# A change to a kernel

A Trainium2 kernel in raw Bass. Each change is traced through the code before it is run; then its result is given, and at the end why.

## The inputs

From the reference program:

~~~python
kernel_name = 'mk_decoder_preln_d1_seqx_r4_3c2e36'
~~~

The reference program's inputs, by name, type and shape:

~~~text
x: float32 [8, 256, 512]
ctx_2048: float32 [8, 256, 512]
mask_BxSx4224_bf0: bool [8, 256, 1056]
L0_attn_w_qkv: float32 [512, 1536]
L0_attn_w_out: float32 [512, 512]
L0_xattn_wq: float32 [512, 512]
L0_xattn_wk: float32 [512, 512]
L0_xattn_wv: float32 [512, 512]
L0_xattn_wo: float32 [512, 512]
L0_ffn_wg: float32 [512, 8]
L0_ffn_W: float32 [8, 512, 512]
L0_ffn_b: float32 [8, 512]
~~~

## The kernel

This version passes the check below. Parts that the changes do not touch are left out, as marked.

~~~python
import math
from contextlib import ExitStack
import concourse.bass as bass
from concourse import mybir
F32 = mybir.dt.float32
F32R = mybir.dt.float32r
BF16 = mybir.dt.bfloat16
F16 = mybir.dt.float16
I32 = mybir.dt.int32
U32 = mybir.dt.uint32
ALU = mybir.AluOpType
ACT = mybir.ActivationFunctionType
AX = mybir.AxisListType
P = 128
B, S, D = 8, 256, 512
# ... lines 16 to 21 left out
E = 8
# ... lines 23 to 48 left out
def self_attention(nc, ident, x, w_qkv, w_out, x1, xin, xr, xn, x1_out, x1_last_out, stage, stage_in, next_weights,
# ... lines 50 to 53 left out
    with ExitStack() as cx:
# ... lines 55 to 216 left out
        def _(sp):
# ... lines 218 to 269 left out
            with sp.Fori(2, B - 2) as n:
# ... lines 271 to 278 left out
        def _(pool):
# ... lines 280 to 356 left out
            with pool.Fori(1, B - 2) as n:
# ... lines 358 to 364 left out
        def _(act):
# ... lines 366 to 430 left out
            with act.Fori(1, B - 2) as n:
# ... lines 432 to 437 left out
        def _(pe):
# ... lines 439 to 542 left out
            with pe.Fori(1, B - 1) as n:
# ... lines 544 to 549 left out
        def _(dve):
# ... lines 551 to 643 left out
            with dve.Fori(1, B - 2) as n:
# ... lines 645 to 649 left out
class Routing:
    SLOTS_OF = B * S
    ROWS = E * SLOTS_OF + (E + 3) * P
    STEPS = 9
    def __init__(self, nc, cx):
        sb = lambda n, s, d=F32: cx.enter_context(nc.sbuf_tensor("r_" + n, s, d))
        sem = lambda n: cx.enter_context(nc.semaphore("r_" + n))
        self.table = nc.dram_tensor("slots", [self.ROWS, 2], I32).ap()
# ... lines 658 to 662 left out
        self.before, self.ones = sb("before", [P, P], BF16), sb("ones", [P, P], BF16)
        self.next_i, self.next = sb("next_i", [P, E], I32), sb("next", [P, E])
        self.place, self.slot, self.slot_i = sb("place", [P, TB, E]), sb("slot", [P, TB]), sb("slot_i", [P, TB], U32)
        self.entry = sb("entry", [P, TB, 2], I32)
        self.token = sb("token", [P, TB])
        self.ranks_ps = cx.enter_context(nc.psum_tensor("r_ranks", [P, TB + 1, E], F32))
        self.consts, self.token_done, self.entries_in = sem("consts"), sem("token_done"), sem("entries_in")
        self.step, self.diff_done, self.ex_done = sem("step"), sem("diff_done"), sem("ex_done")
        self.onehot_done, self.gate_done = sem("onehot_done"), sem("gate_done")
        self.ranks_done, self.slot_done = sem("ranks_done"), sem("slot_done")
    CONSTS = 8
    def constants(self, nc, pool):
        nc.gpsimd.memset(self.before[:], 1.0).then_inc(self.consts, 1)
        nc.gpsimd.memset(self.ones[:], 1.0).then_inc(self.consts, 1)
        nc.gpsimd.iota(self.rank_i[:], pattern=[[-1, E]], base=E, channel_multiplier=0).then_inc(self.consts, 1)
        nc.gpsimd.iota(self.next_i[:], pattern=[[self.SLOTS_OF, E]], base=0, channel_multiplier=0).then_inc(self.consts, 1)
        nc.gpsimd.iota(self.entry[:, :, 0], pattern=[[P, TB]], base=0, channel_multiplier=1).then_inc(self.token_done, 1)
        pool.wait_ge(self.consts, 4)
        pool.wait_ge(self.token_done, 1)
        nc.gpsimd.tensor_copy(self.rank[:], self.rank_i[:]).then_inc(self.consts, 1)
        nc.gpsimd.tensor_copy(self.next[:], self.next_i[:]).then_inc(self.consts, 1)
        nc.gpsimd.tensor_copy(self.token[:], self.entry[:, :, 0]).then_inc(self.consts, 1)
        nc.gpsimd.affine_select(out=self.before[:], in_=self.before[:], compare_op=ALU.is_gt, fill=0.0, base=0,
                                pattern=[[1, P]], channel_multiplier=-1).then_inc(self.consts, 1)
    def choose(self, nc, dve, n):
        done = n * self.STEPS
        over_e = lambda t: free_ap(t, 0, [[1, TB], [0, E]])
        nc.vector.tensor_reduce(self.lmax[:], self.logits[:], AX.X, ALU.max).then_inc(self.step, 1)
        dve.wait_ge(self.step, done + 1)
        nc.vector.tensor_tensor(self.diff[:], self.logits[:], over_e(self.lmax[:]), ALU.subtract).then_inc(self.diff_done, 1)
        nc.vector.tensor_tensor(self.eq[:], self.logits[:], over_e(self.lmax[:]), ALU.is_equal).then_inc(self.step, 1)
        dve.wait_ge(self.step, done + 2)
        nc.vector.tensor_tensor(self.eq[:], self.eq[:], free_ap(self.rank[:], 0, [[0, TB], [1, E]]), ALU.mult)\
            .then_inc(self.step, 1)
        dve.wait_ge(self.step, done + 3)
        nc.vector.tensor_reduce(self.best[:], self.eq[:], AX.X, ALU.max).then_inc(self.step, 1)
        dve.wait_ge(self.step, done + 4)
        nc.vector.tensor_tensor(self.onehot[:], self.eq[:], over_e(self.best[:]), ALU.is_equal).then_inc(self.onehot_done, 1)
        dve.wait_ge(self.ex_done, n + 1)
        nc.vector.tensor_reduce(self.gsum[:], self.ex[:], AX.X, ALU.add).then_inc(self.step, 1)
        dve.wait_ge(self.step, done + 5)
        dve.wait_ge(self.token_done, n + 1)
        nc.vector.reciprocal(self.entry[:, :, 1].bitcast(F32), self.gsum[:]).then_inc(self.gate_done, 1)
    def exponentials(self, nc, act, n):
        act.wait_ge(self.diff_done, n + 1)
        nc.scalar.activation(self.ex[:], self.diff[:], ACT.Exp).then_inc(self.ex_done, 1)
    def count(self, nc, pe, n):
        pe.wait_ge(self.onehot_done, n + 1)
        out, oh = self.ranks_ps, self.onehot
        nc.tensor.matmul(out[:, 0, :], self.before[:], oh[:, 0, :], start=True, stop=True)
        for t in range(TB):
            nc.tensor.matmul(out[:, t + 1, :], self.ones[:], oh[:, 0, :], start=True, stop=False)
            m = nc.tensor.matmul(out[:, t + 1, :], (self.before if t + 1 < TB else self.ones)[:], oh[:, 1, :],
                                 start=False, stop=True)
        m.then_inc(self.ranks_done, 1)
    assert TB == 2
    def place_tokens(self, nc, dve, n):
        done = n * self.STEPS
        dve.wait_ge(self.ranks_done, n + 1)
        nc.vector.tensor_tensor(self.place[:], self.ranks_ps[:, 0:TB, :], free_ap(self.next[:], 0, [[0, TB], [1, E]]),
                                ALU.add).then_inc(self.step, 1)
        dve.wait_ge(self.step, done + 6)
        nc.vector.tensor_tensor(self.place[:], self.place[:], self.onehot[:], ALU.mult).then_inc(self.step, 1)
        nc.vector.tensor_tensor(self.next[:], self.next[:], self.ranks_ps[:, TB, :], ALU.add).then_inc(self.step, 1)
        dve.wait_ge(self.step, done + 8)
        nc.vector.tensor_reduce(self.slot[:], self.place[:], AX.X, ALU.add).then_inc(self.step, 1)
        dve.wait_ge(self.step, done + 9)
        nc.vector.tensor_copy(self.slot_i[:], self.slot[:]).then_inc(self.slot_done, 1)
    def store_entries(self, nc, pool, tick, n):
        pool.wait_ge(self.gate_done, n + 1)
        pool.wait_ge(self.slot_done, n + 1)
        pool.sem_inc(tick, 1)
        for t in range(TB):
            pool.indirect_dma_start(self.table, bass.IndirectOffsetOnAxis(ap=self.slot_i[:, t:t + 1], axis=0),
                                    self.entry[:, t, :], None).then_inc(self.entries_in, 16)
    def next_tokens(self, nc, pool, tick, n):
        pool.wait_ge(self.entries_in, (n + 1) * 16 * TB)
        pool.sem_inc(tick, 1)
        nc.gpsimd.tensor_scalar(self.token[:], self.token[:], float(S), None, ALU.add).then_inc(self.consts, 1)
        pool.wait_ge(self.consts, n + self.CONSTS + 1)
        pool.sem_inc(tick, 1)
        nc.gpsimd.tensor_copy(self.entry[:, :, 0], self.token[:]).then_inc(self.token_done, 1)
class Blocks:
    COUNT = NT + E - 1
    AHEAD = 4
    RX = 6
    KNOWN = -(-((B - 1) * S - E * (P - 1)) // P)
    REST = COUNT + AHEAD - KNOWN
    CONSTS = 9
    def __init__(self, nc, cx, x2n, stage):
        sb = lambda n, s, d=F32: cx.enter_context(nc.sbuf_tensor("k_" + n, s, d))
        sem = lambda n: cx.enter_context(nc.semaphore("k_" + n))
        self.x2n, self.stage = x2n, stage
        columns = self.COUNT + self.AHEAD
        self.upto = sb("upto", [P, E, E])
        self.full_i, self.full = sb("full_i", [P, NT], I32), sb("full", [P, NT])
        self.block_i, self.block_no = sb("block_i", [P, columns], I32), sb("block_no", [P, columns])
        self.first_i, self.first = sb("first_i", [P, E], I32), sb("first", [P, E])
        self.number, self.over = sb("number", [P, E]), sb("over", [P, E, NT])
        self.blocks, self.cum, self.end = sb("blocks", [P, E]), sb("cum", [P, E, E]), sb("end", [P, E])
        self.reach, self.known = sb("reach", [P, 1 + E]), sb("known", [P, E])
        self.skip, self.more, self.base = sb("skip", [P, E - 1]), sb("more", [P, E - 1]), sb("base", [P, self.REST])
        self.past, self.at = sb("past", [P, self.REST, E]), sb("at", [P, self.REST, E - 1])
        self.at_sum, self.owner = sb("at_sum", [P, self.REST]), sb("owner", [P, self.REST])
        self.at_i, self.owner_i = sb("at_i", [P, columns], I32), sb("owner_i", [P, columns], I32)
        self.tab, self.gather_no = sb("tab", [P, columns, 2], I32), sb("gather_no", [P, self.RX, 1], U32)
        self.consts, self.step = sem("consts"), sem("step")
        self.known_done, self.at_done, self.owner_done = sem("known_done"), sem("at_done"), sem("owner_done")
        self.tab_in, self.rows_in = ([sem(f"{n}{i}") for i in range(self.RX)] for n in ("tab_in", "rows_in"))
        self.first_no_done = sem("first_no_done")
        self.steps = 0
    def constants(self, nc, pool):
        columns = self.COUNT + self.AHEAD
        nc.gpsimd.memset(self.upto[:], 1.0).then_inc(self.consts, 1)
        nc.gpsimd.memset(self.reach[:], 0.0).then_inc(self.consts, 1)
        nc.gpsimd.iota(self.full_i[:], pattern=[[P, NT]], base=0, channel_multiplier=0).then_inc(self.consts, 1)
        nc.gpsimd.iota(self.block_i[:], pattern=[[1, columns]], base=0, channel_multiplier=0).then_inc(self.consts, 1)
        nc.gpsimd.iota(self.first_i[:], pattern=[[Routing.SLOTS_OF, E]], base=0, channel_multiplier=0)\
            .then_inc(self.consts, 1)
        pool.wait_ge(self.consts, 5)
        nc.gpsimd.affine_select(out=self.upto[:], in_=self.upto[:], compare_op=ALU.is_ge, fill=0.0, base=0,
                                pattern=[[1, E], [-1, E]], channel_multiplier=0).then_inc(self.consts, 1)
        nc.gpsimd.tensor_copy(self.full[:], self.full_i[:]).then_inc(self.consts, 1)
        nc.gpsimd.tensor_copy(self.block_no[:], self.block_i[:]).then_inc(self.consts, 1)
        nc.gpsimd.tensor_copy(self.first[:], self.first_i[:]).then_inc(self.consts, 1)
    def then(self, dve, instruction):
        self.steps += 1
        instruction.then_inc(self.step, 1)
        dve.wait_ge(self.step, self.steps)
    def counts(self, nc, dve, less):
        then = lambda instruction: self.then(dve, instruction)
        then(nc.vector.tensor_tensor(self.over[:], free_ap(self.number[:], 0, [[1, E], [0, NT]]),
                                     free_ap(self.full[:], 0, [[0, E], [1, NT]]), ALU.is_gt))
        then(nc.vector.tensor_reduce(self.blocks[:], self.over[:], AX.X, ALU.add))
        if less is not None:
            then(nc.vector.tensor_tensor(self.blocks[:], self.blocks[:], less, ALU.subtract))
        then(nc.vector.tensor_tensor(self.cum[:], self.upto[:], free_ap(self.blocks[:], 0, [[0, E], [1, E]]), ALU.mult))
        then(nc.vector.tensor_reduce(self.end[:], self.cum[:], AX.X, ALU.add))
    def positions(self, nc, dve, end, base, at_i, owner_i, at_done, owner_done):
        then = lambda instruction: self.then(dve, instruction)
        n = at_i.shape[-1]
        past, at, at_sum, owner = self.past[:, 0:n, :], self.at[:, 0:n, :], self.at_sum[:, 0:n], self.owner[:, 0:n]
        then(nc.vector.tensor_tensor(past, free_ap(end, 0, [[0, n], [1, E]]), free_ap(self.block_no[:], 0, [[1, n], [0, E]]),
                                     ALU.is_le))
        then(nc.vector.tensor_tensor(at, past[:, :, 0:E - 1], free_ap(self.skip[:], 0, [[0, n], [1, E - 1]]), ALU.mult))
        then(nc.vector.tensor_reduce(at_sum, at, AX.X, ALU.add))
        if base is None:
            m = nc.vector.scalar_tensor_tensor(at_i, self.block_no[:, 0:n], float(P), at_sum, ALU.mult, ALU.add)
        else:
            m = nc.vector.tensor_tensor(at_i, base, at_sum, ALU.add)
        m.then_inc(at_done, 1)
        then(nc.vector.tensor_reduce(owner, past, AX.X, ALU.add))
        nc.vector.tensor_scalar(owner_i, owner, float(E - 1), None, ALU.min).then_inc(owner_done, 1)
    def known_blocks(self, nc, dve, routing):
        then = lambda instruction: self.then(dve, instruction)
        dve.wait_ge(self.consts, self.CONSTS)
        then(nc.vector.scalar_tensor_tensor(self.number[:], routing.next[:], float(1 - P), self.first[:], ALU.add,
                                            ALU.subtract))
        self.counts(nc, dve, None)
        then(nc.vector.tensor_scalar(self.reach[:, 1:], self.end[:], float(self.KNOWN), None, ALU.min))
        then(nc.vector.tensor_tensor(self.known[:], self.reach[:, 1:], self.reach[:, 0:E], ALU.subtract))
        then(nc.vector.tensor_scalar(self.skip[:], self.known[:, 0:E - 1], -float(P), float(Routing.SLOTS_OF), ALU.mult,
                                     ALU.add))
        self.positions(nc, dve, self.reach[:, 1:], None, self.at_i[:, 0:self.KNOWN], self.owner_i[:, 0:self.KNOWN],
                       self.known_done, self.known_done)
        then(nc.vector.tensor_tensor(self.more[:], self.known[:, 1:], self.known[:, 0:E - 1], ALU.subtract))
        then(nc.vector.tensor_scalar(self.more[:], self.more[:], float(P), float(Routing.SLOTS_OF), ALU.mult, ALU.add))
        then(nc.vector.tensor_scalar(self.base[:], self.block_no[:, 0:self.REST], self.known[:, 0:1], float(P), ALU.add,
                                     ALU.mult))
    def other_blocks(self, nc, dve, routing):
        then = lambda instruction: self.then(dve, instruction)
        then(nc.vector.tensor_tensor(self.number[:], routing.next[:], self.first[:], ALU.subtract))
        self.counts(nc, dve, self.known[:])
        then(nc.vector.scalar_tensor_tensor(self.skip[:], self.blocks[:, 0:E - 1], -float(P), self.more[:], ALU.mult, ALU.add))
        self.positions(nc, dve, self.end[:], self.base[:], self.at_i[:, self.KNOWN:], self.owner_i[:, self.KNOWN:],
                       self.at_done, self.owner_done)
    def number_of(self, i, k):
        return i * self.RX + k
    def turn(self, i, k):
        return i + k // self.RX
    def entries(self, sp, table, i, k):
        m = self.number_of(i, k)
        if k >= self.RX:
            sp.wait_ge(self.tab_in[k % self.RX], 16 * self.turn(i, k))
        row = sp.value_load(self.at_i[0:1, m:m + 1] if isinstance(m, int) else self.at_i[0:1, bass.ds(m, 1)],
                            min_val=0, max_val=Routing.ROWS - P)
        place = self.tab[:, m, :] if isinstance(m, int) else self.tab[:, bass.ds(m, 1), :].rearrange("p o c -> p (o c)")
        sp.dma_start(place, table[bass.ds(row, P), :]).then_inc(self.tab_in[k % self.RX], 16)
    def rows(self, k, columns):
        place, part = divmod(k % self.RX, self.RX // STAGED)
        first_column = part * 2 * D
        return self.stage[place][:].rearrange("p c n -> p (c n)")[:, first_column + columns.start:
                                                                  first_column + columns.stop]
    def gather(self, pool, tick, k):
        pool.sem_inc(tick, 1)
        pool.indirect_dma_start(self.rows(k, slice(0, 2 * D)), None, self.x2n,
                                bass.IndirectOffsetOnAxis(ap=self.gather_no[:, k % self.RX, :], axis=0),
                                bounds_check=B * S - 1, oob_is_err=False).then_inc(self.rows_in[k % self.RX], 16)
    def first_gather(self, nc, pool, tick, experts, k):
        if k % (self.RX // STAGED) == 0:
            experts.wait_split(pool, E - STAGED + k // (self.RX // STAGED))
# ... lines 864 to 889 left out
    def low(self, engine, e, pieces=range(DC)):
# ... lines 891 to 901 left out
def cross_attention(nc, ident, routing, blocks, x1, x1_out, x1_last_out, ctx, ctx_t, wo, wg,
# ... lines 903 to 907 left out
    with ExitStack() as cx:
# ... lines 909 to 924 left out
        assert KC == DC and KEYS == D and 2 * S == D
        xt3 = flat.rearrange("p (c n) -> p c n", c=DC)
        unused = flat[:, 0:Routing.ROWS // P * 2].bitcast(I32).rearrange("p (k c) -> p k c", c=2)
        assert Routing.ROWS % P == 0
# ... lines 929 to 972 left out
        def _(sp):
# ... lines 974 to 1013 left out
            with sp.Fori(1, B - 2) as n:
# ... lines 1015 to 1019 left out
            for k in range(Blocks.KNOWN):
                blocks.entries(sp, routing.table, 0, k)
        @block.gpsimd
        def _(pool):
# ... lines 1024 to 1033 left out
            nc.gpsimd.iota(unused[:, :, 0], pattern=[[1, Routing.ROWS // P]], base=B * S,
                           channel_multiplier=Routing.ROWS // P).then_inc(unused_done, 1)
# ... lines 1036 to 1044 left out
            with pool.Fori(1, B - 2) as n:
# ... lines 1046 to 1066 left out
        def _(act):
# ... lines 1068 to 1096 left out
            with act.Fori(1, B - 1) as n:
# ... lines 1098 to 1106 left out
        def _(pe):
# ... lines 1108 to 1121 left out
            def job(j, n):
# ... lines 1123 to 1174 left out
                else:
                    if i == 0:
                        pe.wait_ge(job_ev, ev_at("Y1", n))
                    if i == 0 and isinstance(n, int) and n == 0:
                        pe.wait_ge(wg_in, 16)
                        pe.wait_ge(routing.consts, Routing.CONSTS)
# ... lines 1181 to 1189 left out
            with pe.Fori(1, B - 1) as n:
# ... lines 1191 to 1195 left out
        def _(dve):
# ... lines 1197 to 1208 left out
                                            ALU.subtract, ALU.mult).then_inc(ready, 1)
            def ln2_stats(k):
                dve.wait_ge(x_in, (k - 1) * 16)
                dve.sem_inc(tick, 1)
                norm_stats(0, k - 2, xin, ln_dve)
            def ln2_apply(k):
                dve.wait_ge(ln_rstd, k - 1)
                norm_apply(0, xn, xin, xn_ready)
            def lo_part(j, n):
                dve.wait_ge(job_hi, hi_at(j, n))
                hi, lo, src = parts_of(j, n)
                nc.vector.tensor_tensor(lo, src, hi.bitcast(F32), ALU.subtract).then_inc(job_ev, 1)
            def ctx_lo(k):
                dve.wait_ge(c_hi, k)
                nc.vector.tensor_tensor(v_lo[:, 0:TB, :], cin[:], v_hi[:, 0:TB, :].bitcast(F32),
                                        ALU.subtract).then_inc(c_split, 1)
            def ctx_t_lo(k):
                dve.wait_ge(ct_hi, k)
                nc.vector.tensor_tensor(kt_lo[:, :, 0:S], cin_t[:], kt_hi[:, :, 0:S].bitcast(F32),
                                        ALU.subtract).then_inc(ct_split, 1)
            def batch(n):
                for j in order(n):
                    if j[0] == "s":
                        q = int(j[1])
                        dve.wait_ge(job_done, done_at(j, n))
                        dve.sem_inc(tick, 1)
                        nc.vector.tensor_reduce(smax[:, q:q + 1], bank(j, n)[:, :], AX.X, ALU.max).then_inc(max_done, 1)
                        dve.wait_ge(max_done, n * TB + q + 1)
                        nc.vector.tensor_scalar(nmax[:, q:q + 1], smax[:, q:q + 1], -scale, None, ALU.mult)\
                            .then_inc(mx_done, 1)
                    elif j[0] == "y":
                        i = int(j[1])
                        if i == 0:
                            dve.wait_ge(xr_in, 16 * (n + 1))
                            wait(dve, x2_out, 16 * n)
                            dve.wait_ge(rinv_done, n + 1)
                        dve.wait_ge(job_done, done_at(j, n))
                        nc.vector.scalar_tensor_tensor(x2_sb[:, i, :], bank(j, n)[:, :], rinv[:, i:i + 1], xr[:, i, :],
                                                       ALU.mult, ALU.add).then_inc(job_ev, 1)
                    elif j[0] == "Y":
                        dve.wait_ge(job_done, done_at(j, n))
                        nc.vector.tensor_copy(xt3[:, :, int(j[1]) * P:(int(j[1]) + 1) * P],
                                              bank(j, n)[:, :].rearrange("p (c n) -> p c n", c=DC)).then_inc(job_ev, 1)
                    elif j[0] == "l":
                        dve.wait_ge(job_done, done_at(j, n))
                        nc.vector.tensor_copy(routing.logits[:, int(j[1]), :], bank(j, n)[:, 0:E]).then_inc(job_ev, 1)
                    else:
                        lo_part(j, n)
                    if j == route_after(n) and has_routing(n):
                        dve.wait_ge(job_ev, ev_at("l1", n - 1))
                        dve.sem_inc(tick, 1)
                        routing.choose(nc, dve, n - 1)
                    if j == ("k1" if order(n) is ORDER else "o3") and has_routing(n):
                        routing.place_tokens(nc, dve, n - 1)
                    if j == "s1" and order(n) is ORDER:
                        ctx_t_lo(n + 1)
                    if j == "o3" and order(n) is ORDER:
                        ctx_lo(n + 1)
                    if order(n) is LAST and j in LOWS:
                        experts.low(nc.vector, *LOWS[j])
                    if order(n) is LAST and j == "o3":
                        blocks.known_blocks(nc, dve, routing)
                    if j == "p1":
                        nc.vector.reciprocal(rinv[:], rsum[:]).then_inc(rinv_done, 1)
                    if j == "y1":
                        dve.wait_ge(job_ev, ev_at("y1", n))
                        dve.sem_inc(tick, 1)
                        norm_stats(1, n, x2_sb, ln3_dve)
                    if j == ("k2" if order(n) is ORDER else "y1"):
                        wait(dve, xn3_out, 16 * n)
                        dve.wait_ge(ln3_rstd, n + 1)
                        norm_apply(1, xn3_sb, x2_sb, xn3_ready)
                    if j in ("p1", "o1") and (not isinstance(n, int) or n < B - 2):
                        (ln2_stats if j == "p1" else ln2_apply)(n + 2)
            batch(0)
            dve.wait_ge(routing.consts, Routing.CONSTS)
            with dve.Fori(1, B - 2) as n:
                batch(n)
            batch(B - 2)
            experts.low(nc.vector, 0)
            batch(B - 1)
def mixture_of_experts(nc, ident, routing, blocks, x2n_out, bias_sb, bias_in, out, experts):
# ... lines 1291 to 1296 stand in the diff
    assert (BLOCKS - FIRST) % RX == 0 and RX % YB == 0 and FIRST > YB and RX > BEHIND
    assert FIRST <= KNOWN < FIRST + RX - 1 and KNOWN >= AHEAD
    assert STAGED * DC * D == RX * 2 * D and RX % STAGED == 0
    assert E * Routing.SLOTS_OF + (BLOCKS + AHEAD - N // P) * P <= Routing.ROWS
    with ExitStack() as cx:
        sb = lambda n, s, d=F32: cx.enter_context(nc.sbuf_tensor("c_" + n, s, d))
        sem = lambda n: cx.enter_context(nc.semaphore("c_" + n))
        wt_hi, wt_lo = experts.hi, experts.lo
        xt_hi, xt_lo = sb("xt_hi", [P, 2, D], F32R), sb("xt_lo", [P, 2, D], F32R)
        y_sb = sb("y_sb", [P, YB, D])
        tab, tab_in, rows_in, rows = blocks.tab, blocks.tab_in, blocks.rows_in, blocks.rows
        owner_i, gather_no = blocks.owner_i, blocks.gather_no
        number_of, turn = blocks.number_of, blocks.turn
        scatter_no = sb("scatter_no", [P, RX, 1], U32)
        ring = [cx.enter_context(nc.psum_tensor(f"c_bank{i}", [P, D], F32)) for i in range(RING)]
        t_ps, y_ps = ring[0:2], ring[2:4]
        out_done = [sem(f"out_done{i}") for i in range(RX)]
        tick_pool, tick_act = sem("tick_pool"), sem("tick_act")
        gather_no_done, scatter_no_done = sem("gather_no_done"), sem("scatter_no_done")
        t_done, xt_hi_done, xt_done = sem("t_done"), sem("xt_hi_done"), sem("xt_done")
        y_done, bias_done, fin_done = sem("y_done"), sem("bias_done"), sem("fin_done")
        block = cx.enter_context(nc.Block())
        def blocks_loop(engine, step):
            for k in range(FIRST):
                step(0, k)
            with engine.Fori(0, (BLOCKS - FIRST) // RX) as i:
                for k in range(FIRST, FIRST + RX):
                    step(i, k)
        def column(t, i, k, c):
            return t[:, k, c:c + 1] if isinstance(i, int) else t[:, bass.ds(i * RX + k, 1), c]
        @block.sync
        def _(sp):
            sp.wait_ge(routing.entries_in, 16 * NT)
            sp.wait_ge(blocks.at_done, 1)
            alone = RX + (BLOCKS + AHEAD) % RX
            for k in range(KNOWN, alone):
                blocks.entries(sp, routing.table, 0, k)
            with sp.Fori(0, (BLOCKS + AHEAD - alone) // RX) as i:
                for k in range(alone, alone + RX):
                    blocks.entries(sp, routing.table, i, k)
        @block.gpsimd
        def _(pool):
            for k in range(2, AHEAD):
                blocks.first_gather(nc, pool, tick_pool, experts, k)
            routing.store_entries(nc, pool, tick_pool, B - 1)
            def gather(i, k):
                m = number_of(i, k)
                if isinstance(i, int) and k % (RX // STAGED) == 0:
                    experts.wait_split(pool, E - STAGED + k // (RX // STAGED))
                if k == KNOWN:
                    for stored in x2n_out:
                        pool.wait_ge(stored, 16 * B)
                pool.wait_ge(gather_no_done, m + 1 - AHEAD)
                blocks.gather(pool, tick_pool, k)
            def scatter(i, k):
                m = number_of(i, k)
                pool.wait_ge(fin_done, m + 1)
                pool.wait_ge(scatter_no_done, m + 1)
                pool.sem_inc(tick_pool, 1)
                pool.indirect_dma_start(out, bass.IndirectOffsetOnAxis(ap=scatter_no[:, k % RX, :], axis=0),
                                        y_sb[:, k % YB, :], None, bounds_check=N - 1, oob_is_err=False)\
                    .then_inc(out_done[k % RX], 16)
            def step(i, k):
                if k >= AHEAD:
                    gather(i, k)
                if k >= BEHIND:
                    scatter(i, k - BEHIND)
            blocks_loop(pool, step)
            for m in range(BLOCKS - BEHIND, BLOCKS):
                scatter(0, m)
            for k in range(BLOCKS - RX, BLOCKS):
                pool.wait_ge(out_done[k % RX], 16 * (turn(0, k) + 1))
        @block.scalar
        def _(act):
            routing.exponentials(nc, act, B - 1)
            def gather_numbers(i, k):
                act.wait_ge(tab_in[k % RX], (turn(i, k) + 1) * 16)
                act.sem_inc(tick_act, 1)
                nc.scalar.copy(gather_no[:, k % RX, :], column(tab, i, k, 0)).then_inc(gather_no_done, 1)
            def scatter_numbers(i, k):
                nc.scalar.copy(scatter_no[:, k % RX, :], column(tab, i, k, 0)).then_inc(scatter_no_done, 1)
            def step(i, k):
# ... lines 1379 to 1385 stand in the diff
            scatter_numbers(0, BLOCKS - 1)
        @block.tensor
        def _(pe):
            routing.count(nc, pe, B - 1)
            experts.all_split(pe)
            def transposes(i, k):
                m = number_of(i, k)
                pe.wait_ge(rows_in[k % RX], (turn(i, k) + 1) * 16)
                if k >= 2:
                    pe.wait_ge(xt_done, m - 1)
                for c in range(DC):
                    t = nc.tensor.transpose(t_ps[k % 2][:, c * P:(c + 1) * P],
                                            rows(k, slice(D + c * P, D + (c + 1) * P)), ident[:])
                t.then_inc(t_done, 1)
            def product(i, k):
                m = number_of(i, k)
                if k == KNOWN:
                    pe.wait_ge(blocks.owner_done, 1)
                e = pe.value_load(owner_i[0:1, bass.ds(m, 1)] if not isinstance(m, int) else owner_i[0:1, m:m + 1],
                                  min_val=0, max_val=E - 1)
                pe.wait_ge(xt_done, m + 1)
                if k >= 2:
                    pe.wait_ge(bias_done, m - 1)
                y = three_pass(nc.tensor.matmul, y_ps[k % 2][:, :],
                               ([xt_hi[:, k % 2, c * P:(c + 1) * P] for c in range(DC)],
                                [xt_lo[:, k % 2, c * P:(c + 1) * P] for c in range(DC)]),
                               ([wt_hi[:, c, bass.ds(e * D, D)] for c in range(DC)],
                                [wt_lo[:, c, bass.ds(e * D, D)] for c in range(DC)]))
                y.then_inc(y_done, 1)
            def step(i, k):
                transposes(i, k)
                if k >= 1:
                    product(i, k - 1)
            blocks_loop(pe, step)
            product(0, BLOCKS - 1)
        @block.vector
        def _(dve):
            routing.choose(nc, dve, B - 1)
            routing.place_tokens(nc, dve, B - 1)
            dve.wait_ge(bias_in, 16)
            def finish(i, k):
                m = number_of(i, k)
                if k == KNOWN:
                    dve.wait_ge(blocks.owner_done, 1)
                e = dve.value_load(owner_i[0:1, bass.ds(m, 1)] if not isinstance(m, int) else owner_i[0:1, m:m + 1],
                                   min_val=0, max_val=E - 1)
                if k >= YB:
                    dve.wait_ge(out_done[(k - YB) % RX], (turn(i, k - YB) + 1) * 16)
                dve.wait_ge(y_done, m + 1)
                nc.vector.tensor_tensor(y_sb[:, k % YB, :], y_ps[k % 2][:, :], bias_sb[:, bass.ds(e * D, D)], ALU.add)\
                    .then_inc(bias_done, 1)
                dve.wait_ge(bias_done, m + 1)
                gate = column(tab, i, k, 1).bitcast(F32)
                nc.vector.scalar_tensor_tensor(y_sb[:, k % YB, :], y_sb[:, k % YB, :], gate, rows(k, slice(0, D)),
                                               ALU.mult, ALU.add).then_inc(fin_done, 1)
            def step(i, k):
                m = number_of(i, k)
                dve.wait_ge(xt_hi_done, m + 1)
                nc.vector.tensor_tensor(xt_lo[:, k % 2, :], t_ps[k % 2][:, :], xt_hi[:, k % 2, :].bitcast(F32),
                                        ALU.subtract).then_inc(xt_done, 1)
                if isinstance(i, int) and k == 1:
                    blocks.other_blocks(nc, dve, routing)
                if k >= 1:
                    finish(i, k - 1)
            blocks_loop(dve, step)
            finish(0, BLOCKS - 1)
def program(nc, x, ctx, ctx_t, w_qkv, w_out, wq, wk, wv, wo, wg, w, bias, out):
    with ExitStack() as cx:
        ident = cx.enter_context(nc.sbuf_tensor("ident", [P, P], F32))
        x1 = nc.dram_tensor("x1", [B * S, D], F32).ap()
        x2n = nc.dram_tensor("x2n", [B * S, 2 * D], F32).ap()
        stage_tensor = lambda i: cx.enter_context(nc.sbuf_tensor(f"stage{i}", [P, DC, D], F32))
        stage = [stage_tensor(i) for i in range(STAGED)]
        sem = lambda n: cx.enter_context(nc.semaphore(n))
        x1_out, x1_last_out, x2n_out = sem("x1_out"), sem("x1_last_out"), (sem("x2_out"), sem("xn3_out"))
        rows_tensor = lambda n: cx.enter_context(nc.sbuf_tensor(n, [P, TB, D], F32))
        xin, xr, xn = rows_tensor("xin"), rows_tensor("xr"), rows_tensor("xn")
        stage_in = [sem(f"stage_in{i}") for i in range(STAGED)]
        experts = ExpertWeights(nc, cx, stage)
        self_attention(nc, ident, x, w_qkv, w_out, x1, xin, xr, xn, x1_out, x1_last_out, stage, stage_in, (wq, wk, wv),
                       ctx, ctx_t, experts)
        routing = Routing(nc, cx)
        blocks = Blocks(nc, cx, x2n, stage)
# ... lines 1469 to 1474 left out
def kernel(x, ctx_2048, mask_BxSx4224_bf0, L0_attn_w_qkv, L0_attn_w_out, L0_xattn_wq, L0_xattn_wk, L0_xattn_wv,
# ... lines 1476 to 1480 left out
    columns = lambda t: np.swapaxes(np.asarray(t), -1, -2)
    arrays = {"x": rows(x), "ctx": rows(ctx_2048), "ctx_t": columns(ctx_2048).reshape(B * D, S), "w_qkv": L0_attn_w_qkv,
              "w_out": L0_attn_w_out, "wq": columns(L0_xattn_wq), "wk": columns(L0_xattn_wk),
              "wv": columns(L0_xattn_wv), "wo": columns(L0_xattn_wo), "wg": L0_ffn_wg, "w": columns(L0_ffn_W),
# ... lines 1485 to 1493 left out
~~~

## The check

Each version is built for the chip and then run in the instruction-level simulator with its race detector on. The run must end, and the outputs must be finite and agree with the reference within bounds. A version can fail by a data race, a semaphore race, a deadlock, NaN or inf, wrong values, a read of memory that it has not written, or a refusal by the build. The simulator fills memory that was never written with NaN and refuses most reads of bytes that still belong to an earlier tile.

## Change 1, to the kernel above

~~~diff
--- before.py
+++ after.py
@@ -1291,6 +1291,7 @@
     N = B * S
     BLOCKS, AHEAD, RX, KNOWN = Blocks.COUNT, Blocks.AHEAD, Blocks.RX, Blocks.KNOWN
     BEHIND = 5
+    LOOK = 3
     FIRST = 5
     YB = 3
     RING = 7
@@ -1379,7 +1380,8 @@
                 m = number_of(i, k)
                 act.wait_ge(t_done, m + 1)
                 nc.scalar.copy(xt_hi[:, k % 2, :], t_ps[k % 2][:, :]).then_inc(xt_hi_done, 1)
-                gather_numbers(i, k + AHEAD)
+                if k + LOOK >= AHEAD:
+                    gather_numbers(i, k + LOOK)
                 if k >= 1:
                     scatter_numbers(i, k - 1)
             blocks_loop(act, step)
~~~

### Trace

1. Hunk 1 adds the build-time constant `LOOK = 3`. Hunk 2 changes the activation-queue `step`: `gather_numbers(i, k + AHEAD)` (AHEAD = 4) becomes `gather_numbers(i, k + LOOK)`, skipped when `k + LOOK < AHEAD`. Touched: `tab` columns read, `gather_no` slots written, waits on `tab_in`, increments of `gather_no_done`. No shape, bank or operand type changes.

2. Constants: B·S = 2048 tokens give NT = 16, consistent with `wait_ge(routing.entries_in, 16 * NT)` for B·TB = 16 stores. BLOCKS = 16+8−1 = 23. KNOWN = ceil((1792−1016)/128) = 7. FIRST = 5, RX = 6, so there are five static trips, then three trips of k = 5..10.

3. Which numbers are now made? Static trips: k = 0 skips (3 < 4), k = 1 makes 4, k = 2 makes 5, k = 3 makes 6, k = 4 makes 7. Loop i = 0 makes 8..13, i = 1 makes 14..19, i = 2 makes 20..25. There is no gap or repeat at 7/8 or 13/14. The guard is true throughout the loop body, so no trip is lost there.

4. Does the pool's count still name the right number? `pool.wait_ge(gather_no_done, m + 1 - AHEAD)`: gather 4 needs 1, and the first increment is number 4. Gather 10 needs 7, and numbers 4..10 are seven increments. Gather 22 needs 19, met by number 22 in activation step 19. The guard keeps the first increment at block 4, so the wait still names its own producer.

5. Can the later production close a cycle? Gather k needs activation step k−3, which waits `t_done >= k-2`, hence transposes of k−3 and the rows of k−3. The pool issued that gather three steps earlier. Start: gathers 2 and 3 are issued first; gather 4 needs step 1, hence rows 1; gather 5 needs step 2, hence rows 2. Before gather 6 the pool does scatter 0, which needs `fin_done >= 1`: the vector queue's step 1, needing only `xt_hi_done >= 2`. Middle: gather 12 needs activation step 9; preceding scatter 6 needs finish 6 in vector step 7, whose copies need rows 7. The chain descends in block number.

6. Could the activation queue block on a table entry that depends on itself? Entry 7 and later await `blocks.at_done`, produced by `other_blocks` in vector step 1. That needs `xt_hi_done >= 2`, issued in activation step 1 before its gather-number wait. Number 7 is now awaited in step 4. The entries themselves wait only on earlier `tab_in` values. No cycle.

7. Is a `gather_no` slot overwritten under a live gather? Step k writes slot (k+3)%6, last used by gather k−3. The act wait `t_done >= k+1` follows transposes of k, which in tensor order follow transposes of k−3 and their full `rows_in` wait. At k = 3, number 6 overwrites slot 0 after gather 0 completed. `rows_in` closes this.

8. `scatter_numbers` and `finish` read `tab` without their own `tab_in` wait. Does the shorter lead expose them? Scatter number k−1 at step k: number k−1 was awaited at step k−4 for k−1 ≥ 4. The vector gate read of column k−1 follows `xt_hi_done >= k+1`, an increment after that wait. Column 4 is awaited in activation step 1 and used in step 5. Columns 0..3 were never awaited by this `step`; their first awaiting code is left out and unchanged by the diff.

9. `scatter_no` reuse did not depend on the moved call: at step k, slot (k−1)%6 was used by scatter k−7. Transposes of k wait `xt_done >= k-1`, from vector step k−2, after finish k−4 waited `out_done` of k−7. Closed for the calls inside `step`.

10. What wait disappears? Number 26 was awaited in old step 22; new step 22 stops at 25. Entry 26 is still issued by the sync queue, after `tab_in[2]` reaches 64, and its completion to 80 has no waiter. No block above 22 is gathered or scattered, and columns are disjoint, so column 26 has no printed reader. The printed part shows no later reuse of `tab`. How a run's end treats an unawaited load is not shown; this remains a small risk, not a conflicting access.

11. Weighing: counts, slots and dependency cycles hold. The riskiest access is the `gather_no` rewrite with a distance of three, closed by `pe.wait_ge(rows_in[k % RX], ...)` before the `t_done` that the activation queue awaits. The remaining doubt is the unawaited entry 26. The forecast is a pass with less prefetch distance.

Verdict before the run: it passes the check (chance of passing: 86 in 100).

### Result

The version failed with a semaphore race.

~~~text
SemaphoreRace: The program ends on core 0 but no engine of the core is ordered after these semaphore increments. Wait for each on core 0 before the program ends (a plain Pool drain also waits for Pool's own DMAs):
  semaphore $185 k_tab_in2: SP (I-6706) (incremented it to 80)
~~~

## Trying a fix

Step 10 already names it: `tab_in[2]`, reported as `k_tab_in2`, is raised to 80 by SP's entry 26, which lost its waiter with `gather_numbers(i, k + LOOK)`. A repair must order an engine after that load; a final activation wait does so without reshaping the sync loop.

~~~diff
--- before.py
+++ after.py
@@ -1387,4 +1387,6 @@
             blocks_loop(act, step)
             scatter_numbers(0, BLOCKS - 1)
+            for k in range(BLOCKS + LOOK, BLOCKS + AHEAD):
+                act.wait_ge(tab_in[k % RX], (turn(0, k) + 1) * 16)
         @block.tensor
         def _(pe):
~~~

The added range holds only 26, so the activation queue ends by waiting for `tab_in[2] >= 80`. Entries 2, 8, 14, 20 and 26 supply exactly five increments of 16. Entries 23 to 25 are awaited in steps 20 to 22. SP needs nothing from the end of the activation queue, so no cycle forms. A second hidden race elsewhere is the small remaining risk; the slot and count checks make a pass likely. Chance of passing: 94 in 100.

The patched version passed the check.

The pass confirms that the load of entry 26 was the only fault the check held against the change; the patched version was not run on a chip. The patch cures it: the added wait puts the activation queue after a real completion. It keeps the shorter look-ahead, but also a load whose data no printed line reads. The printed bounds `alone` and `sp.Fori` are the other place to mend, with `LOOK` for `AHEAD`. That mend would not issue entry 26 at all, so the try's "A repair must order an engine after that load" is too strict.

## Why change 1 failed

The deciding rule comes from the message: every DMA's increment must have an engine ordered after it when the program ends, whether or not its data is read. Before the change, the activation queue's last `gather_numbers` call, with `k + AHEAD`, gave that order through its own `tab_in` wait. No printed line reads column 26 of `tab`, so nothing printed makes the outputs depend on the load. The Trainium skill's page "DMA: Bandwidth & Descriptors" says that only the full 16 means landed; harm on a chip is unclear.

The trace in hindsight. Step 10 found the fault and let it go: "How a run's end treats an unawaited load is not shown; this remains a small risk, not a conflicting access." The error was testing only for a conflicting reader, although the check names semaphore races separately. The printed code pointed the other way: every other last `tab_in` increment has a matching activation wait, and the Pool program closes with waits on `out_done` for its last six scatters. Step 11 then filed a certain omission, present on every schedule, as remaining doubt and forecast a pass. The patched version supplies just the wait that step 10 saw disappear.

Step 5 also has a slip: the vector queue's step 1 does not need "only `xt_hi_done >= 2`" to reach `fin_done >= 1`. Finish 0 also waits for `y_done >= 1`, from product 0 in the tensor queue's step 1, and `other_blocks` runs before it. No cycle follows from that.

To carry over. When a change shortens a consumer's look-ahead, recount the producer's last DMAs against the consumer's last waits, per semaphore. Under this check a DMA's final increment that no engine is ordered after fails, even if nobody reads the data.
